# A change to a kernel

A Trainium2 kernel in raw Bass. Each change is traced through the code before it is run; then its result is given, and at the end why.

## The inputs

From the reference program:

~~~python
kernel_name = 'mk_xattn_seq_d4_seqx_r8_f4bdc3'
~~~

The reference program's inputs, by name, type and shape:

~~~text
x: float32 [64, 64, 256]
ctx_1024: float32 [64, 64, 128]
pos_1xS: int32 [1, 64]
mask_BxS2_bk0: bool [64, 64]
mask_BxS_ik0: int32 [64, 64]
L0_xattn_W_mem: float32 [256, 128]
L0_xattn_W_gate: float32 [256, 512]
L0_xattn_b_gate: float32 [256]
L0_xattn_norm_w: float32 [256]
L1_xattn_ln_q_g: float32 [256]
L1_xattn_ln_q_b: float32 [256]
L1_xattn_Wq: float32 [256, 1024]
L1_xattn_Wkv: float32 [128, 2048]
L1_xattn_Wo: float32 [1024, 256]
L1_xattn_attn_gate: float32 [1]
L1_xattn_ln_ff_g: float32 [256]
L1_xattn_ln_ff_b: float32 [256]
L1_xattn_W1: float32 [256, 1024]
L1_xattn_W2: float32 [1024, 256]
L1_xattn_ff_gate: float32 [1]
L2_xattn_ln_in_w: float32 [256]
L2_xattn_ln_post_attn_w: float32 [256]
L2_xattn_ln_post_cross_w: float32 [256]
L2_xattn_v_qkv: float32 [256, 768]
L2_xattn_l_qkv: float32 [256, 768]
L2_xattn_v_dense: float32 [256, 256]
L2_xattn_l_dense: float32 [256, 256]
L2_xattn_cq_w: float32 [256, 128]
L2_xattn_ckv_w: float32 [128, 256]
L2_xattn_cdense_w: float32 [128, 256]
L2_xattn_v_gate: float32 [256, 688]
L2_xattn_v_up: float32 [256, 688]
L2_xattn_v_down: float32 [688, 256]
L2_xattn_l_gate: float32 [256, 688]
L2_xattn_l_up: float32 [256, 688]
L2_xattn_l_down: float32 [688, 256]
L3_xattn_ln_in_w: float32 [256]
L3_xattn_ln_post_attn_w: float32 [256]
L3_xattn_ln_post_cross_w: float32 [256]
L3_xattn_v_qkv: float32 [256, 768]
L3_xattn_l_qkv: float32 [256, 768]
L3_xattn_v_dense: float32 [256, 256]
L3_xattn_l_dense: float32 [256, 256]
L3_xattn_cq_w: float32 [256, 128]
L3_xattn_ckv_w: float32 [128, 256]
L3_xattn_cdense_w: float32 [128, 256]
L3_xattn_v_gate: float32 [256, 688]
L3_xattn_v_up: float32 [256, 688]
L3_xattn_v_down: float32 [688, 256]
L3_xattn_l_gate: float32 [256, 688]
L3_xattn_l_up: float32 [256, 688]
L3_xattn_l_down: float32 [688, 256]
~~~

## The kernel

This version passes the check below. Parts that the changes do not touch are left out, as marked.

~~~python
from contextlib import ExitStack
import numpy as np
import concourse.bass as bass
from concourse import mybir
ALU = mybir.AluOpType
ACT = mybir.ActivationFunctionType
F32 = mybir.dt.float32
BF16 = mybir.dt.bfloat16
I32 = mybir.dt.int32
U8 = mybir.dt.uint8
AX_X = mybir.AxisListType.X
P = 128
B, S, D, E = 64, 64, 256, 128
# ... lines 14 to 19 left out
DT = D // P
H = 16
L1_HD, L1_INNER, L1_FF = 64, 1024, 1024
JT = L1_INNER // P
NF = L1_FF // P
HD, CHD = D // H, E // H
FF = 688
FT = -(-FF // P)
FR = FF - (FT - 1) * P
LATE = 48
NEG = -3.3e38
# ... lines 31 to 37 stand in the diff
PARTNER = [p + HD // 2 if p % HD < HD // 2 else p - HD // 2 for p in range(32)]
GAINS = ["L0_norm_w", "L0_b_gate", "L1_ln_q_g", "L1_ln_q_b", "L1_ln_ff_g", "L1_ln_ff_b",
         "L2_ln_in_w", "L2_ln_post_cross_w", "L2_ln_post_attn_w",
         "L3_ln_in_w", "L3_ln_post_cross_w", "L3_ln_post_attn_w"]
HALVED = (4, 5, 7, 8)
NORM_RUNS = [(n, h) for n in range(9) for h in range(2 if n in HALVED else 1)]
def norm_steps(n, at, h=0, gap=3.0):
# ... lines 45 to 48 left out
def l0_stage():
    steps = [(0, "load"), (0, "masks"), (0, "x", 0), (0.5, "x", 1), (1.0, "ctx"), (3.0, "mem", 0), (3.9, "mem", 1),
             (4.8, "memN", 0), (5.7, "memN", 1), (7.0, "scores", ("l0", 0)), (9.5, "prob", ("l0", 0)),
             (12.0, "trans", ("l0", 0)), (14.0, "l0pv", 0), (15.0, "l0pv", 1), (17.0, "gate", 0),
             (20.5, "gate", 1), (22.0, "fuse", 0), (24.0, "fuse", 1)]
    return steps + norm_steps(0, 26.0) + norm_steps(1, 36.0), 46.0
def l1_stage():
    steps = []
    for j in range(JT):
        at, e, key = 17.4 * (j // 2), j % 2, ("l1", 1, j)
        steps += [(at + 2.6 * e, "l1k", j), (at + 2.6 * e + 0.9, "l1q", j), (at + 5.5 + 4.0 * e, "l1v", j),
                  (at + 5.4 + 0.01 * e, "scores", key), (at + 8.0 + 3.5 * e, "prob", key), (at + 13.5 + 7.0 * e, "trans", key),
                  (at + 25.9 + 8.7 * e, "wo", j)]
        if e:
            steps.append((at + 22.1, "pv", key))
    end = 8.7 * JT
    steps = [step for step in steps if step[0] < end + 2.0]
    done = {step[1:] for step in steps}
    for j in range(JT):
        for k, (when, step) in enumerate(((0.5, ("trans", ("l1", 1, j))), (2.0, ("pv", ("l1", 1, j))), (5.0, ("wo", j)))):
            if step not in done and (step[0] != "pv" or j % 2):
                steps.append((end + when + 0.1 * j, *step))
# ... lines 71 to 78 left out
    at = 9.0
# ... lines 80 to 88 left out
        at = c * i + 1.5
# ... lines 90 to 94 left out
        at = c * (3 + 4 * h + 2.5) + 1.5 + 2.8
        steps += [(at, "dense", n, h), *norm_steps(3 * n - 2, at + 1.2, h, 2.0)[:2], (at + 2.4, "cq", n, h)]
    at = 8 * c + 1.5
# ... lines 98 to 120 left out
def phase(*lanes):
    tokens = []
    for s, turn, steps, *points in lanes:
        if 0 <= turn < TURNS:
            own, common = zip(*points)
            tokens += [(float(np.interp(when, own, common)), n, (step, s, turn, *where))
                       for n, (when, step, *where) in enumerate(sorted(steps, key=lambda v: v[0]))]
    return [(when, token) for when, _, token in sorted(tokens, key=lambda v: v[:2])]
BESIDE_ATTENTION = ((0, 0), (10, 9), (10.1, 28), (14, 50), (14.1, 51), (28, 66), (28.1, 92), (38.4, 106), (45, 110))
def first_use(token):
    return token[1:3] == (0, 0)
def attention_lane(n):
    return q_stage(n)[0] + [(when + q_stage(n)[1], *step) for when, *step in attention_stage(n)[0]]
def global_order():
    order = []
    def then(*lanes):
        start = max((when for when, _ in order), default=0.0)
        order.extend((start + when, token) for when, token in phase(*lanes))
    (l0, _), (l1, end), (f1, _), (finish, _) = l0_stage(), l1_stage(), f1_stage(), out_stage()
    then((0, 0, l0, (0, 0), (46, 46)), (1, 0, l0, (0, 8), (46, 54)))
    at = next(n for n, (_, token) in enumerate(order) if token == ("memN", 0, 0, 1))
    order.insert(at + 1, (order[at][0], ("table", 0, 0)))
    whole = ((0, 0), (110, 110))
    for turn in range(TURNS):
        lanes = [(0, turn, l1, (0, 0), (end, end)), (0, turn, f1, (0, end + 1), (32, end + 33))]
# ... lines 146 to 149 left out
        then((0, turn, attention_lane(2), *whole), (1, turn, l1, (0, 3), (end - 11, 80), (end, 92)), (1, turn, f1, (0, 92.5), (32, 125)))
# ... lines 151 to 153 left out
        then((1, turn, ffn_stage(3)[0], (0, 0), (45, 45)), (0, turn, finish, (0, 2), (3, 4)), (0, turn + 1, l0, (0, 5), (46, 46)))
    then((1, TURNS - 1, finish, (0, 0), (3, 3)))
    return [(when, token) for when, token in order if token[0] != "weigh" or first_use(token)]
LATE_AT = {3: 0, 5: 1, 6: 3, 8: 4}
# ... lines 158 to 164 stand in the diff
    n = where[0] if where else None
    def chain(*costs):
        return [(engine, cost, k - 1 if k else None) for k, (engine, cost) in enumerate(costs)]
    if step == "scores":
# ... lines 169 to 171 left out
        return chain(("PE", 0.02 if where[0][2] % 2 else {"l1": 2.0, "self": 1.35, "cross": 1.05}[kind]), *softmax)
    if step == "prob":
        return chain(("DVE", 0.85 if by_vector(where[0]) else 0.2), ("POOL", 0.6 if kind == "l0" else 1.05))
    if step == "trans":
        return chain(("PE", 0.25), ("ACT", 0.4)) if kind == "l0" else chain(("PE", 0.5), ("ACT", 0.55))
    if step == "pv":
        return chain(("PE", {"l1": 1.35, "self": 0.4, "cross": 0.75}[kind]), ("DVE", {"l1": 1.3, "self": 0.4, "cross": 0.25}[kind]))
# ... lines 179 to 182 left out
    if step == "spread":
        own = chain(("PE", 0.3 if n in HALVED else 0.45), ("DVE", {0: 1.5, 1: 2.45, 2: 2.45, 4: 0.95, 7: 0.95, 5: 1.15, 8: 1.15}.get(n, 1.75)))
        return own + [("POOL", 1.5 if n in HALVED else 2.15, 1)] if n in LATE_AT else own
    if step == "table":
        return [("DVE", 3.3, None), ("PE", 0.4, 0), ("ACT", 0.3, None), ("POOL", 0.1, 0)]
    if step == "rot":
        return [("DVE", 1.45, None), ("POOL", 2.4, None)]
    if step == "keys":
        return [("POOL", 2.15, None)]
    if step == "weigh":
        return [("POOL", 1.7, None)]
    if step == "u":
        return chain(*(() if where[1] == FT - 1 else (("PE", 2.2),)), ("DVE", 1.0), ("POOL", 1.4))
# ... lines 196 to 209 left out
def follows(step, turn, where):
    n, last = (where[0], where[-1]) if where else (None, None)
    norm = 3 * n - 3 if step in ("qk", "v") else None
    def of(engine, *names):
        return [(engine, turn, *name) for name in names if not isinstance(name[-1], int) or name[-1] >= 0]
# ... lines 215 to 217 left out
        before = [(None, turn - 1, "store"), (None, turn - 1, "u", 3, FT - 1)] if turn else []
        return of(None, ("load",)) + before
    if step in ("x", "ctx"):
# ... lines 221 to 223 left out
    if step in ("mem", "memN"):
        return of(None, ("x", 0), ("x", 1), ("ctx",))
    if step in ("scores", "prob", "trans", "pv"):
        key = where[0]
# ... lines 228 to 234 left out
        if step in ("trans", "prob"):
# ... lines 236 to 238 left out
        if key[0] == "l1":
            return of(None, ("l1k", key[2] | 1), ("l1q", key[2] | 1))
# ... lines 241 to 254 left out
    if step == "values":
        return of(None, ("cv", n)) + (of("PE", ("pv", ("cross", n, 2 * last - 3))) if last > 1 else [])
    if step == "weigh":
        return of("PE", ("g", n, last - 1)) if last else of("DVE", ("sums", 5 if n == 2 else 8, 0))
    if step == "g":
        return of(None, ("weigh", *where)) + of("DVE", ("spread", 5 if n == 2 else 8, 1)) + of(None, ("silu", n, last - 2)) + of("DVE", ("u", n, last - 2))
    if step == "u":
        return of(None, ("silu", *where)) + of("PE", ("down", n, last - 2)) + of("POOL", ("u", n, last - 2)) + (of("DVE", ("u", n, last - 1)) if last == FT - 1 else [])
    return {"l0pv": of(None, ("trans", ("l0", 0)), ("memN", 0), ("memN", 1)),
            "gate": of(None, ("l0pv", 0), ("l0pv", 1)), "fuse": of(None, ("gate", 0), ("gate", 1)),
# ... lines 265 to 271 stand in the diff
            "rope": of(None, ("rot", *where)), "cv": of(None, ("keys", n, 3)), "ck": of(None, ("keys", n, 3)) + of("PE", ("scores", ("self", n, 7))),
            "dense": of(None, ("pv", ("self", n, 4 * (last or 0) + 3))), "cq": of(None, ("dense", n, last)),
            "cdense": of(None, ("pv", ("cross", n, 4 * (last or 0) + 3)), ("dense", n, 1)), "silu": of(None, ("g", *where)),
            "down": of("DVE", ("u", *where)), "out": of(None, ("res3", 3)) + of("POOL", ("u", 3, FT - 1)), "store": of(None, ("out", 1))}[step]
# ... lines 276 to 280 left out
PAIRED = ("l1", "self", "cross")
TOGETHER = ("l1", "cross")
def product(key):
    return (*key[:2], key[2] | 1) if key[0] in TOGETHER else key
# ... lines 285 to 291 stand in the diff
    return step, None if step in SHARED else s, engine
def schedule(nominal):
    place = {token: when - (0.0 if token[0] in BULK else LEAD) for when, token in nominal}
    heads = {}
    for _, token in nominal:
        heads.setdefault((token[0], token[1]), []).append(token)
    for queue in heads.values():
        queue.reverse()
    left = {s: sorted((token for _, token in nominal if token[1] == s), key=lambda token: -place[token]) for s in range(STREAMS)}
    clock = {engine: 0.0 for engine in ("PE", "DVE", "ACT", "POOL", "SP")}
# ... lines 302 to 306 left out
    chunks = []
    holds, bank_of, held_by = [None] * (BANKS - 2) + [("table", 0, 0)] * 2, {}, {}
    def leave(token):
        if token is None:
            return 0.0
        step = token[0]
        if step == "sum":
            return over.get(({"wo": "res1", "w2": "res2", "down": "res3"}[token[2][0]], *token[2][1:]))
        if step == "table":
            return over.get(token)
        if step == "pv":
            return end.get(((*token[:3], product(token[3])), "DVE"))
        if step in ("spread", "scores"):
# ... lines 320 to 325 left out
    def inputs(token):
        if token not in ready_at:
# ... lines 328 to 344 left out
    def room(token):
        step, s, turn, *where = token
        key = where[0] if where else None
        if step == "weigh":
            return slot()
        if begins_chunk(token):
            there, free = slot(), banks(1)
            return None if there is None or free is None else max(there, free)
        if step in FILL_STEPS and parts(step, where)[0][0] == "PE":
# ... lines 354 to 372 left out
        if step in ("wo", "w2", "down"):
# ... lines 374 to 377 left out
    def banks(count):
        free = free_banks()
# ... lines 380 to 385 left out
    def later(token, engine):
# ... lines 387 to 392 left out
        if step == "trans":
# ... lines 394 to 397 left out
            return end[("pv", *unit[:2], product(unit[2])) if unit[2][0] != "l0" else ("l0pv", *unit[:2], 1), "PE"]
        return 0.0
    orders_set, number = set(), {}
    while True:
# ... lines 402 to 404 left out
        if not any(left.values()) and not any(waiting.values()):
            return orders, pauses, begin, end, bank_of, held_by, chunks
        horizon = min(place[tokens[-1]] for tokens in left.values() if tokens) + REACH if any(left.values()) else 0.0
        found = []
        for queue in heads.values():
            if queue and place[queue[-1]] < horizon:
                token = queue[-1]
                at = inputs(token)
                if at is not None:
                    free = room(token)
                    if free is not None:
                        for k, (engine, cost, follow) in enumerate(parts(token[0], token[3:])):
                            if follow is None:
                                found.append((max(at + HOP, free + HOP, clock[engine]), place[token], engine, token, k, at, free))
                                break
        for (_, _, engine), queue in waiting.items():
            if queue:
                token, k, at = queue[0]
                free = later(token, engine)
                if free is not None:
                    found.append((max(max(at, free) + HOP, clock[engine]), place[token], engine, token, k, at, 0.0))
        first = min(found)
        start, _, engine, token, k, at, free = min((f for f in found if f[2] == first[2] and f[0] <= first[0] + SLACK), key=lambda f: f[1])
        step, s, turn, *where = token
        pieces = parts(step, where)
# ... lines 430 to 436 stand in the diff
            for j, (other, _, follow) in enumerate(pieces):
                if follow is None and j != k:
                    waiting.setdefault(key_of(step, s, other), []).append((token, j, at))
            if engine == "PE":
                pauses[token] = int(max(0.0, at - max(clock["PE"], free)) / FILLER)
            if (step in FILL_STEPS or step == "trans") and engine == "PE":
                hold(token, free_banks()[0][1])
            if step == "scores":
                if where[0][0] not in PAIRED:
                    hold(token, free_banks()[0][1])
                elif where[0][2] % 2 == 0:
                    (_, one), (_, other) = free_banks()[:2]
# ... lines 449 to 451 left out
                units.append(token[1:])
            if step == "trans":
                number[token] = len(transposed)
                transposed.append(token[1:])
            if step == "pv":
                (_, one), *others = free_banks()
                hold(token, one)
                if where[0][0] == "l1":
# ... lines 460 to 462 left out
            if step in ("wo", "w2", "down"):
                use = accumulation(token)
                if use not in uses:
                    uses.append(use)
                    for m, (_, b) in enumerate(free_banks()[:2]):
# ... lines 468 to 470 left out
        orders[engine].append(token)
        begin[token, engine] = start
        clock[engine] = end[token, engine] = start + pieces[k][1]
        for j, (other, _, follow) in enumerate(pieces):
            if follow == k:
                waiting.setdefault(key_of(step, s, other), []).append((token, j, clock[engine]))
        if all((token, other) in end for other, _, _ in pieces):
            over[token] = max(end[token, other] for other, _, _ in pieces)
ORDER, PAUSES, BEGIN, END, BANK, HELD, CHUNK_USES = schedule(global_order())
BEFORE_TABLE = set(ORDER["PE"][:ORDER["PE"].index(("table", 0, 0)) + 1])
CHUNKS = {chunk: n for n, (chunk, _) in enumerate(CHUNK_USES)}
CHUNK_ENDS = [ends for _, ends in CHUNK_USES]
def transfers():
    found = [(BEGIN[token, "SP"], token) for token in ORDER["SP"] if token[0] == "store" or token[2]]
    for chunk, n in CHUNKS.items():
        found.append((END[CHUNK_ENDS[n - SLOTS], "PE"] if n >= SLOTS else -1.0, ("chunk", *chunk)))
    for token in ORDER["POOL"]:
        if token[0] == "weigh":
            found.append((END[token, "POOL"], ("keep", *token[1:])))
    return [token for _, token in sorted(found, key=lambda v: v[0])]
ORDER["SP"] = transfers()
def counted(*steps, engine="PE"):
    return [token for token in ORDER[engine] if token[0] in steps]
def numbered(tokens):
    return {token: n for n, token in enumerate(tokens)}
# ... lines 496 to 502 left out
PV = numbered(token[1:] for token in counted("pv"))
# ... lines 504 to 515 left out
        self.sem, self.per_turn = sem, per_turn
    def at(self, turn, count):
        return self.sem, turn * self.per_turn + count
class Stream:
    pass
def xattn_kernel(nc, a, out):
    ctx = ExitStack()
    scratch = nc.dram_tensor("differences", (2 * FT, P, 3, DT * P), F32).ap()
    def sb(name, shape, dt=F32):
        return ctx.enter_context(nc.sbuf_tensor(name, shape, dt))
    def pb(name):
        return ctx.enter_context(nc.psum_tensor(name, [P, T], F32))
    def sem(name):
        return ctx.enter_context(nc.semaphore(name))
    def pair(name, per_turn):
# ... lines 531 to 539 stand in the diff
        w_ckv[n] = sb(f"w{n}_ckv", [P, 2 * E])
        w_cdense[n] = sb(f"w{n}_cdense", [P, D])
        for e in "lv":
            w_qkv[n, e] = sb(f"w{n}_{e}_qkv", [P, DT, 3 * D])
            w_dense[n, e] = sb(f"w{n}_{e}_dense", [P, DT, D])
    w_ring = sb("w_ring", [P, SLOTS, 1536])
    gains = sb("gains", [P, len(GAINS), DT])
    small = sb("small", [P, 8])
# ... lines 548 to 550 left out
    ident = sb("ident", [P, P])
    rotate = sb("rotate", [P, P])
    ones = sb("ones", [P, P])
    cos_sin = sb("cos_sin", [P, 2, S])
    head_rows = sb("head_rows", [P, 2, 8], BF16)
    ident_bf = sb("ident_bf", [P, P], BF16)
    causal_bf = sb("causal_bf", [P, S], BF16)
    parity_bf = sb("parity_bf", [P, P], BF16)
    Ebuf = sb("Ebuf", [P, UNITS, T])
    PT = sb("PT", [P, PTS, T])
    sq = sb("sq", [P, DT, T])
    minus_max = sb("minus_max", [P, UNITS, 8])
    row_sum = sb("row_sum", [P, UNITS, 8])
    row_rcp = sb("row_rcp", [P, 3, 8])
# ... lines 565 to 568 left out
    for x in "ab":
        st = Stream()
        st.xT = sb(f"xT_{x}", [P, DT, T])
        st.ctxT = sb(f"ctxT_{x}", [P, T])
        st.xs = sb(f"xs_{x}", [P, 2, DT, T])
        st.xn, st.xv = st.xs[:, 0], st.xs[:, 1]
        st.masks = sb(f"masks_{x}", [P, 2, T], BF16)
        st.all, st.is_v = st.masks[:, 0, :], st.masks[:, 1, :]
        media = sb(f"media_{x}", [P, PAIRS * S // 2])
        st.media_bias = media[:, :].bitcast(BF16).rearrange("p (a s) -> p a s", s=S)
        raw = sb(f"media_raw_{x}", [2, PAIRS * S // 4])
        st.media_words = raw[:, :].bitcast(I32)
        st.media_raw = raw[:, :].bitcast(U8).rearrange("p (a s) -> p a s", s=S)
        norm = sb(f"norm_{x}", [P, 16])
        st.minus_half_var, st.rstd, st.step_a, st.step_b = (norm[:, k * PAIRS:(k + 1) * PAIRS] for k in range(4))
        st.arena = sb(f"arena_{x}", [P, 7168])
        def part(at, *shape, of=st.arena):
            v = of[:, at:at + int(np.prod(shape))]
# ... lines 587 to 593 left out
        st.x_raw = part(A_VS, PAIRS, D)
        st.ctx_raw = part(A_VS + 1024, PAIRS, E)
        st.types_raw = st.arena[:, A_VS + 1536:A_VS + 2048].bitcast(I32)
        st.memT = part(A_QK, DT, T)
        st.memN = part(A_QK + 1024, 2, 2, D)
        st.l1_k = part(A_K, 4, T)
        st.l1_v = part(A_QK, 2, G, 2, S)
        st.l1_q = part(A_VS, 4, T)
        st.l1_att = st.xv
        st.l1_hid = part(A_K, 3, T)
        st.kbd = part(A_K, 2, 2, 8 * S)
        st.v_self = part(A_VS, G, 8, 32)
        st.v_cross = part(A_VC, 2, 2, 8, 32)
        st.qk = part(A_QK, 4, T)
        st.silu_g = part(A_K, 2, T)
        st.hid_l = part(A_K + 1024, 2, T)
        st.hid_v = part(A_QK, 2, T)
        st.g_copy = part(A_QK + 1024, 2, T)
        st.out_rows = part(A_K, PAIRS, D)
        streams.append(st)
    banks = [pb(f"bank{k}") for k in range(BANKS)]
    first = banks[-2:]
# ... lines 616 to 622 stand in the diff
    scaled, summed, rcp_ready, probs_ready = sem("scaled"), sem("summed"), sem("rcp_ready"), sem("probs_ready")
    pt_full, pt_ready, pv_done = sem("pt_full"), sem("pt_ready"), sem("pv_done")
    sq_ready, sq_added = sem("sq_ready"), sem("sq_added")
    loaded = pair("loaded", 64)
# ... lines 627 to 638 left out
    l1_k_ready, l1_v_ready, l1_q_ready = pair("l1_k_ready", JT), pair("l1_v_ready", JT), pair("l1_q_ready", JT)
    o_taken = pair("o_taken", JT + 24)
    wo_done, hid_ready, w2_done = pair("wo_done", JT), pair("hid_ready", NF), pair("w2_done", NF)
# ... lines 642 to 647 left out
    kept = [sem(f"kept{k}") for k in range(SLOTS)]
# ... lines 649 to 651 left out
    def full(token):
        return proj_full[FILL[token] % 2]
    def filled(token):
        return full(token), FILL[token] // 2 + 1
    def emptied(token):
# ... lines 657 to 670 left out
        last = where[-1] if where else 0
# ... lines 672 to 686 left out
        if step in ("cv", "ck"):
# ... lines 688 to 694 left out
        if step in ("g", "u"):
# ... lines 696 to 700 left out
        return {"mem": mem_ready, "memN": memN_ready, "l0pv": l0_ctx_ready, "gate": gate_ready, "l1k": l1_k_ready,
                "l1v": l1_v_ready, "l1q": l1_q_ready, "l1h": hid_ready, "out": out_ready}[step][s].at(turn, last + 1)
    def pt_freed(unit):
        s, turn, key = unit
        if key[0] == "l0":
            return filled(("l0pv", s, turn, 1))
        return pv_done, PV[s, turn, product(key)] + 1
    def taken(use):
        s, turn, key = use
        if key[0] == "l1":
            return o_taken[s].at(turn, key[2] + 1)
        return o_taken[s].at(turn, JT + 12 * (key[1] - 2) + (8 if key[0] == "cross" else 0) + key[2] + 1)
# ... lines 713 to 718 stand in the diff
        before = [c for c, k in CHUNKS.items() if c[0] == "ffn" and first_use(c) and k <= m and k % SLOTS == m % SLOTS]
        return kept[m % SLOTS], sum(16 * (3 if c[4] == FT - 1 else 1) for c in before)
    def rarer(v, j):
        if j < FT - 1:
            return [v]
        return [v[:, m, :].rearrange("p (k n) -> p k n", k=DT)[:, :, 0:FR] for m in range(2)] + [v[0:FR, 2, :]]
    def chunk(*key):
# ... lines 726 to 731 stand in the diff
        return ring.rearrange("p (a e c) -> p a e c", a=3, e=2)[:, :, 1, :]
    def ffn_weights(ring):
        v = ring[:, 0:1024].rearrange("p (w k n) -> p w k n", w=4, k=DT)
        return ({"g": {"l": v[:, 0], "v": v[:, 1]}, "u": {"l": v[:, 2], "v": v[:, 3]}},
                {"l": ring[:, 1024:1280], "v": ring[:, 1280:1536]})
# ... lines 737 to 766 left out
    with nc.Block() as block:
        @block.sync
        def _(q):
# ... lines 770 to 782 left out
            def tiles(v):
                return v.rearrange("(t p) n -> p t n", p=P)
            def resident(k, dst, src):
                q.dma_start(dst, src).then_inc(w_loaded[k], 16)
            def load_chunk(*key):
                ring, _ = chunk(*key)
# ... lines 789 to 801 stand in the diff
                    q.dma_start(w_1, tiles(a["L1_W1"])[:, :, 2 * c * P:2 * (c + 1) * P]).then_inc(here, 16)
                    q.dma_start(w_2, tiles(a["L1_W2"])[:, 2 * c:2 * c + 2, :]).then_inc(here, 16)
                    return
                layer, j = key[3:]
                rows = P if j < FT - 1 else FR
                into, down = ffn_weights(ring)
                if not first_use(key):
                    q.wait_ge(*kept_at(layer, j))
                    for dst, src in zip(rarer(rare_share(ring), j), rarer(scratch[FT * (layer - 2) + j], j)):
                        q.dma_start(dst, src).then_inc(here, 16)
                for e in "lv" if first_use(key) else "l":
                    q.dma_start(into["g"][e][:, :, 0:rows], tiles(a[f"L{layer}_{e}_gate"])[:, :, j * P:j * P + rows]).then_inc(here, 16)
                    q.dma_start(into["u"][e][:, :, 0:rows], tiles(a[f"L{layer}_{e}_up"])[:, :, j * P:j * P + rows]).then_inc(here, 16)
                    q.dma_start(down[e][0:rows, :], a[f"L{layer}_{e}_down"][j * P:j * P + rows, :]).then_inc(here, 16)
            load(0, 0)
# ... lines 817 to 828 stand in the diff
                for e in "lv":
                    resident(n, w_qkv[n, e][:, :, :], tiles(a[f"L{n}_{e}_qkv"]))
                    for t in range(2):
                        rows = a[f"L{n}_{e}_dense"][t * P:(t + 1) * P, :].rearrange("(k p) n -> p k n", p=P // 2)
                        resident(n, w_dense[n, e][64 * t:64 * t + 64, :, :], rows)
                resident(n, w_cq[n][:, :, :], tiles(a[f"L{n}_cq_w"]))
                resident(n, w_ckv[n][:, :], a[f"L{n}_ckv_w"])
                resident(n, w_cdense[n][:, :], a[f"L{n}_cdense_w"])
            for step, *where in ORDER["SP"][SLOTS:]:
                if step == "load":
                    load(*where)
                elif step == "chunk":
                    load_chunk(*where)
                elif step == "keep":
                    n, j = where[2:]
                    ring, _ = chunk("ffn", *where)
                    q.wait_ge(weighed, FT * (n - 2) + j + 1)
                    for dst, src in zip(rarer(scratch[FT * (n - 2) + j], j), rarer(rare_share(ring), j)):
                        q.dma_start(dst, src).then_inc(kept_at(n, j)[0], 16)
                elif step == "store":
# ... lines 849 to 858 left out
        def _(pe):
# ... lines 860 to 865 left out
            def fill(token):
                if HELD[token] is not None:
                    pe.wait_ge(*emptied(HELD[token]))
                pause(token, bank(token))
                return bank(token)
# ... lines 871 to 1005 left out
            def stages(every):
                for token in ORDER["PE"]:
# ... lines 1008 to 1017 left out
                    if step == "x":
# ... lines 1019 to 1023 left out
                        last.then_inc(full(token), 1)
                    if step == "ctx":
# ... lines 1026 to 1028 left out
                        last.then_inc(full(token), 1)
                    if step == "mem":
                        m = where[0]
                        b = fill(token)
                        if turn == 0:
                            pe.wait_ge(w_loaded[0], 32)
                        pe.wait_ge(*xT_loaded[s].at(turn, 3))
                        mm(b[:, :], w_mem[:, m * P:(m + 1) * P], st.ctxT[:, :], start=True, stop=True).then_inc(full(token), 1)
                    if step == "memN":
# ... lines 1038 to 1044 left out
                        last.then_inc(full(token), 1)
# ... lines 1046 to 1051 left out
                    if step == "l0pv":
# ... lines 1053 to 1062 left out
                        last.then_inc(full(token), 1)
                    if step == "gate":
                        m = where[0]
                        b = fill(token)
# ... lines 1067 to 1071 left out
                        last.then_inc(full(token), 1)
                    if step == "mean":
                        b = fill(token)
# ... lines 1075 to 1080 left out
                        last.then_inc(full(token), 1)
                    if step == "sums":
                        n, h = where
                        b = fill(token)
# ... lines 1085 to 1088 left out
                        last.then_inc(full(token), 1)
                    if step == "spread":
                        n, h = where
                        b = fill(token)
                        pe.wait_ge(*rstd_ready[s].at(turn, RUN[n, h] + 1))
                        for t in range(2 if n in HALVED else PAIRS):
                            column = st.rstd[:, 2 * h + t:2 * h + t + 1]
                            last = nc.tensor.transpose(b[:, t * P:(t + 1) * P], column.broadcast_to([P, P]), ident[:, :])
# ... lines 1097 to 1116 stand in the diff
                        j = where[0]
                        b = fill(token)
# ... lines 1119 to 1132 stand in the diff
                        j = where[0]
                        ring, there = chunk("f1", s, turn, j // 2)
                        b = fill(token)
                        if j == 0:
                            pe.wait_ge(*xn_ready[s].at(turn, XN_AT[2] + DT))
                        if j % 2 == 0:
                            pe.wait_ge(*there)
                        for k in range(DT):
                            last = mm(b[:, :], f1_weights(ring)[0][:, k, j % 2 * P:(j % 2 + 1) * P], st.xn[:, k, :],
                                      start=(k == 0), stop=(k == DT - 1))
                        last.then_inc(full(token), 1)
                    if step == "w2":
                        j = where[0]
                        ring, _ = chunk("f1", s, turn, j // 2)
                        pe.wait_ge(*hid_ready[s].at(turn, j + 1))
                        acc = accumulate(token, j == 0)
                        for m in range(DT):
                            last = mm(acc[m][:, :], f1_weights(ring)[1][:, j % 2, m * P:(m + 1) * P], st.l1_hid[:, j % 3, :],
                                      start=(j == 0), stop=(j == NF - 1))
                        last.then_inc(w2_done[s].sem, 1)
                    if step == "qk":
                        n, i = where
                        b = fill(token)
# ... lines 1156 to 1158 left out
                        if i == 0:
                            ready_l = [xn_ready[s].at(turn, XN_AT[3 * n - 3] + k + 1) for k in range(DT)]
                            ready_v = [xv_late[s].at(turn, LATE_AT[3 * n - 3] + 1)]
                            if every:
                                ready_v.append(xv_early[s].at(turn, LATE_AT[3 * n - 3] + 1))
                        at = (i // 2) * P + (D if i % 2 == 0 else 0)
                        experts(b[:, :], [w_qkv[n, "l"][:, k, at:at + P] for k in range(DT)],
                                [w_qkv[n, "v"][:, k, at:at + P] for k in range(DT)],
                                [st.xn[:, k, :] for k in range(DT)], [st.xv[:, k, :] for k in range(DT)], every,
                                ready_l, ready_v).then_inc(full(token), 1)
                    if step == "v":
# ... lines 1170 to 1177 left out
                        last.then_inc(full(token), 1)
                    if step == "cv":
# ... lines 1180 to 1186 left out
                        last.then_inc(full(token), 1)
                    if step == "ck":
                        n = where[0]
                        b = fill(token)
                        mm(b[:, :], w_ckv[n][:, 0:E], st.ctxT[:, :], start=True, stop=True).then_inc(full(token), 1)
                    if step == "dense":
# ... lines 1193 to 1201 left out
                        last.then_inc(full(token), 1)
                    if step == "cq":
# ... lines 1204 to 1208 left out
                        last.then_inc(full(token), 1)
                    if step == "cdense":
# ... lines 1211 to 1216 left out
                        last.then_inc(full(token), 1)
                    if step in ("g", "u"):
                        n, j = where
                        rows = P if j < FT - 1 else FR
                        ring, there = chunk("ffn", s, turn, n, j)
                        w = ffn_weights(ring)[0][step]
                        b = fill(token)
                        if step == "g":
                            pe.wait_ge(*((weighed, FT * (n - 2) + j + 1) if first_use(token) else there))
# ... lines 1226 to 1241 left out
                        last.then_inc(full(token), 1)
                    if step == "down":
                        n, j = where
                        rows = P if j < FT - 1 else FR
                        ring, _ = chunk("ffn", s, turn, n, j)
                        w = ffn_weights(ring)[1]
                        pe.wait_ge(*h_ready[s].at(turn, FT * (n - 2) + j + 1))
                        acc = accumulate(token, j == 0)
# ... lines 1250 to 1263 left out
                    if step == "out":
# ... lines 1265 to 1272 left out
                        last.then_inc(full(token), 1)
# ... lines 1274 to 1283 left out
        def _(act):
# ... lines 1285 to 1302 left out
            for token in ORDER["ACT"]:
# ... lines 1304 to 1312 left out
                if step == "ctx":
                    act.wait_ge(*filled(token))
                    A(st.ctxT[:, :], bank(token)[:, :], ACT.Copy).then_inc(xT_loaded[s].sem, 1)
                if step == "mem":
# ... lines 1317 to 1319 left out
                    A(st.memT[:, where[0], :], bank(token)[:, :], ACT.Identity, scale=D ** -0.5).then_inc(mem_ready[s].sem, 1)
# ... lines 1321 to 1356 left out
                if step == "gate":
# ... lines 1358 to 1361 left out
                    A(st.xn[:, m, :], bank(token)[:, :], ACT.Tanh, scale=0.5, bias=gain("L0_b_gate", m)).then_inc(gate_ready[s].sem, 1)
# ... lines 1363 to 1380 left out
                if step == "l1k":
# ... lines 1382 to 1384 left out
                    if j >= 4:
                        act.wait_ge(scores_ready, UNIT[s, turn, ("l1", 1, (j - 4) | 1)] + 1)
                    act.wait_ge(*filled(token))
                    A(st.l1_k[:, j % 4, :], bank(token)[:, :], ACT.Copy).then_inc(l1_k_ready[s].sem, 1)
                if step == "l1q":
                    j = where[0]
                    act.wait_ge(*filled(token))
                    A(st.l1_q[:, j % 4, :], bank(token)[:, :], ACT.Identity, scale=L1_HD ** -0.5).then_inc(l1_q_ready[s].sem, 1)
# ... lines 1393 to 1466 left out
        def _(dve):
# ... lines 1468 to 1481 left out
            for token in ORDER["DVE"]:
# ... lines 1483 to 1518 left out
                if step == "masks":
                    same = by_batch(st.xn[:, 0, :])
                    dve.wait_ge(*loaded[s].at(turn, 64))
                    V.tensor_scalar(st.xn[:, 0, :], st.types_raw, 1.0, None, ALU.is_equal).then_inc(mask_step[s].sem, 1)
# ... lines 1523 to 1612 left out
                if step == "spread":
# ... lines 1614 to 1626 left out
                    if n in (1, 2):
                        for m in range(DT):
                            dve.wait_ge(*normed[s].at(turn, STEP_AT[n] + m + 1))
                            shift = gain("L1_ln_q_b" if n == 1 else "L1_ln_ff_b", m)
                            V.tensor_scalar(st.xn[:, m, :], st.xn[:, m, :], shift, None, ALU.add).then_inc(xn_ready[s].sem, 1)
                    if n in LATE_AT:
                        dve.wait_ge(*xn_ready[s].at(turn, XN_AT[n] + 2 * h + 2))
                        V.tensor_tensor(late(st.xv[:, :, at]), late(st.xn[:, :, at]), late(both(st.is_v[:, at])), ALU.mult).then_inc(xv_late[s].sem, 1)
                if step == "l1v":
                    j, b = where[0], bank(token)
                    if j == 0:
                        dve.wait_ge(*filled(("l0pv", s, turn, 1)))
                    if j >= 4:
                        dve.wait_ge(pv_done, PV[s, turn, ("l1", 1, j // 2 * 2 - 3)] + 1)
# ... lines 1641 to 1644 left out
                if step == "pv":
                    key = where[0]
                    if key[0] == "l1":
                        dve.wait_ge(pv_done, PV[s, turn, key] + 1)
                        for j in (key[2] - 1, key[2]):
                            if j >= 2:
                                dve.wait_ge(*wo_done[s].at(turn, j - 1))
                            V.tensor_copy(st.l1_att[:, j % 2, :], bank((step, s, turn, (*key[:2], j)))[:, :]).then_inc(o_taken[s].sem, 1)
# ... lines 1653 to 1663 left out
                if step in ("res1", "res2"):
                    k = 0 if step == "res1" else 1
                    if k == 0:
                        dve.wait_ge(*wo_done[s].at(turn, JT))
# ... lines 1668 to 1670 left out
                        V.scalar_tensor_tensor(out=st.xT[:, m, :], in0=sums(("wo" if k == 0 else "w2", s, turn))[m][:, :], scalar=gate_scalars[:, k:k + 1],
                                               in1=st.xT[:, m, :], op0=ALU.mult, op1=ALU.add).then_inc(res_done[s].sem, 1)
# ... lines 1673 to 1724 left out
        def _(pool):
# ... lines 1726 to 1728 left out
            for token in ORDER["POOL"]:
# ... lines 1730 to 1740 left out
                if step == "zero_s":
                    pool.wait_ge(*wo_done[s].at(turn, JT))
                    G_.memset(st.arena[:, A_VS:A_VS + 2048], 0.0).then_inc(v_zeroed[s].sem, 1)
                    if turn == 0 and s == 0:
                        for n in (2, 3):
                            pool.wait_ge(w_loaded[n], 16 * 9)
# ... lines 1747 to 1781 left out
                if step == "weigh":
                    n, j = where
                    rows = P if j < FT - 1 else FR
                    ring, there = chunk("ffn", s, turn, n, j)
                    into, down = ffn_weights(ring)
                    pool.wait_ge(*there)
# ... lines 1788 to 1808 left out
def kernel(**inputs):
# ... lines 1810 to 1812 left out
    rows = {"x": np.asarray(inputs["x"]).reshape(B * S, D), "ctx": np.asarray(inputs["ctx_1024"]).reshape(B * S, E),
            "types": np.asarray(inputs["mask_BxS_ik0"]).reshape(B * S), "positions": np.asarray(inputs["pos_1xS"]),
            "media_mask": np.ascontiguousarray(inputs["mask_BxS2_bk0"]).view(np.int32),
            "L0_W_memT": np.asarray(inputs["L0_xattn_W_mem"]).T, "L0_W_gateT": np.asarray(inputs["L0_xattn_W_gate"]).T}
# ... lines 1817 to 1822 stand in the diff
    for j in range(P):
        turn[j + half if j % HD < half else j - half, j] = -1.0 if j % HD < half else 1.0
    rows["c_rotate"] = turn
    lane = np.arange(P)
    rows["c_head_rows"] = np.stack([lane[:, None] // HD == np.arange(8), (lane[:, None] % 64) // CHD == np.arange(8)], 1).astype(np.float32)
    rows["c_self_sum"] = (np.arange(32)[None, :] // 16 == lane[:, None] // 64).astype(np.float32)
    rows["c_cross_sum"] = (np.arange(48)[None, :] // 8 == 2 + lane[:, None] // 64).astype(np.float32)
    rows["c_causal"] = np.where(np.arange(S)[None, :] <= (lane % S)[:, None], 0.0, NEG).astype(np.float32)
    inv = (1.0 / np.float32(10000.0) ** (np.arange(0, HD, 2, dtype=np.float32) / np.float32(HD))).astype(np.float32)
    angle = np.outer(np.arange(S, dtype=np.float32), inv)[:, (lane % HD) % half]
    rows["c_cos_sin"] = np.concatenate([np.cos(angle), np.sin(angle)], 1).astype(np.float32)
    rows["c_index"] = np.arange(S, dtype=np.float32)[:, None]
    rows["c_parity"] = (lane[None, :] // 64 == np.arange(2)[:, None]).astype(np.float32)
    arrays, args = {}, {}
    for name, v in rows.items():
        arrays[f"in_{name}"] = np.ascontiguousarray(v)
        args[name] = nc.dram_tensor(f"in_{name}", v.shape, mybir.dt.from_np(v.dtype), kind="ExternalInput").ap()
    out = nc.dram_tensor("out_x", (B * S, D), F32, kind="ExternalOutput").ap()
    xattn_kernel(nc, args, out)
    r = _run(nc, [arrays], core_ids=[0])
    return r.results[0]["out_x"].reshape(B, S, D)
~~~

## The check

Each version is built for the chip and then run in the instruction-level simulator with its race detector on. The run must end, and the outputs must be finite and agree with the reference within bounds. A version can fail by a data race, a semaphore race, a deadlock, NaN or inf, wrong values, a read of memory that it has not written, or a refusal by the build. The simulator fills memory that was never written with NaN and refuses most reads of bytes that still belong to an earlier tile.

## Change 1, to the kernel above

~~~diff
--- before.py
+++ after.py
@@ -31,7 +31,7 @@
 EPS_RMS, EPS_LN = 1e-6, 1e-5
 RSQRT_UNIT = 1.5 ** (1 / 7)
 RSQRT_SEED = float(0x5F3759DF - (1 << 30) - 3843802)
-SLOTS = 4
+SLOTS = 8
 UNITS = 4
 PTS = 4
 BANKS = 8
@@ -158,7 +158,7 @@
 FILL_STEPS = ("x", "ctx", "mem", "memN", "l0pv", "gate", "mean", "sums", "spread", "l1k", "l1v", "l1q", "l1h",
               "qk", "v", "cv", "ck", "cq", "dense", "cdense", "g", "u", "out")
 FILLER, HOP, SLACK, LEAD, REACH = 0.3, 0.2, 0.1, 10.0, 80.0
-LOADED = 10.0
+LOADED = 6.0
 BULK = ("g", "silu", "u", "down", "l1h", "w2")
 def parts(step, where):
     kind = where[0][0] if where and isinstance(where[0], tuple) else None
@@ -265,7 +265,7 @@
             "mean": of(None, ("spread", 0, 0) if n == 1 else ("res1",)), "sums": of(None, ("squares", *where)),
             "spread": of(None, ("sums", *where)),
             "l1k": of(None, ("ctx",)) + (of("PE", ("scores", ("l1", 1, (last - 4) | 1))) if last is not None and last > 3 else []),
-            "l1v": of("PE", ("l0pv", 1)) + (of("PE", ("pv", ("l1", 1, last // 2 * 2 - 3))) if last is not None and last > 3 else []),
+            "l1v": of("PE", ("l0pv", 1), ("l1k", (last or 0) // 2 * 2)) + (of("PE", ("pv", ("l1", 1, last // 2 * 2 - 3))) if last is not None and last > 3 else []),
             "l1q": of(None, ("spread", 1, 0), ("l1k", last)), "wo": of(None, ("pv", ("l1", 1, (last or 0) | 1))), "res1": of(None, ("wo", JT - 1)),
             "zero_s": of("PE", ("wo", JT - 1)), "res2": of(None, ("w2", NF - 1)), "l1h": of(None, ("spread", 2, 0)) + of("PE", ("w2", (last or 0) - 3)),
             "w2": of(None, ("l1h", last)), "res3": of(None, ("down", n, FT - 1)), "rot": of(None, ("qk", *where), ("rope", n, (last or 0) - 2)),
@@ -285,7 +285,7 @@
 def begins_pair(key):
     return key[0] in TOGETHER and key[2] % 2 == 0
 def begins_chunk(token):
-    return token[0] == "g" and not first_use(token) or token[0] == "l1h" and token[3] % 2 == 0
+    return token[0] == "g" and not first_use(token) or token[0] in ("l1k", "l1h") and token[3] % 2 == 0
 def accumulation(token):
     return token[:3] + (token[3:4] if token[0] == "down" else ())
 def key_of(step, s, engine):
@@ -430,7 +430,9 @@
         if pieces[k][2] is None and token not in orders_set:
             orders_set.add(token)
             heads[step, s].pop()
-            if step == "l1h" and where[0] % 2 == 0:
+            if step == "l1k" and where[0] % 2 == 0:
+                chunks.append((("l1", s, turn, where[0] // 2), ("wo", s, turn, where[0] + 1)))
+            elif step == "l1h" and where[0] % 2 == 0:
                 chunks.append((("f1", s, turn, where[0] // 2), ("w2", s, turn, where[0] + 1)))
             elif step == "weigh" or begins_chunk(token):
                 chunks.append((("ffn", s, turn, *where), ("down", s, turn, *where)))
@@ -531,9 +533,6 @@
         return [Signal(sem(f"{name}_{x}"), per_turn) for x in "ab"]
     w_mem = sb("w_mem", [P, D])
     w_gate = sb("w_gate", [P, 2 * DT, D])
-    w_q = sb("w_q", [P, DT, L1_INNER])
-    w_kv = sb("w_kv", [P, 2 * L1_INNER])
-    w_o = sb("w_o", [P, JT, D])
     w_qkv, w_dense, w_cq, w_ckv, w_cdense = ({} for _ in range(5))
     for n in (2, 3):
         w_cq[n] = sb(f"w{n}_cq", [P, DT, E])
@@ -616,7 +615,7 @@
     s_ident, s_const, s_setup, s_table = sem("s_ident"), sem("s_const"), sem("s_setup"), sem("s_table")
     s_types, s_early, s_blank = sem("s_types"), sem("s_early"), sem("s_blank")
     s_tanh, s_tiled = sem("s_tanh"), sem("s_tiled")
-    w_loaded = {k: sem(f"w_{k}_loaded") for k in (0, 1, 2, 3)}
+    w_loaded = {k: sem(f"w_{k}_loaded") for k in (0, 2, 3)}
     chunk_loaded = [sem(f"chunk{k}_loaded") for k in range(SLOTS)]
     proj_full = [sem(f"proj{i}_full") for i in range(2)]
     scores_ready, maxed, lowered, exped = sem("scores_ready"), sem("maxed"), sem("lowered"), sem("exped")
@@ -713,6 +712,8 @@
     def sums(token):
         return [banks[BANK["sum", m, accumulation(token)]] for m in range(DT)]
     def loads(key):
+        if key[0] == "l1":
+            return 1
         return 2 if key[0] == "f1" else 6 if first_use(key) or key[4] == FT - 1 else 4
     def kept_at(n, j):
         m = CHUNKS["ffn", 0, 0, n, j]
@@ -726,6 +727,11 @@
         n = CHUNKS[key]
         count = sum(16 * loads(c) for c, m in CHUNKS.items() if m <= n and m % SLOTS == n % SLOTS)
         return w_ring[:, n % SLOTS, :], (chunk_loaded[n % SLOTS], count)
+    def l1_weights(s, turn, j):
+        ring, there = chunk("l1", s, turn, j // 2)
+        v = ring.rearrange("p (i e n) -> p i e n", i=6, e=2)
+        return {"k": v[:, 0, j % 2], "v": v[:, 1], "q": ring[:, 512:1024].rearrange("p (k e n) -> p k e n", k=DT, e=2)[:, :, j % 2],
+                "o": ring[:, 1024:1536].rearrange("p (e d) -> p e d", e=2)[:, j % 2]}, there
     def f1_weights(ring):
         return (ring[:, 0:512].rearrange("p (k n) -> p k n", k=DT), ring[:, 512:1024].rearrange("p (t d) -> p t d", t=2))
     def rare_share(ring):
@@ -789,13 +795,18 @@
                 n = CHUNKS[key]
                 if n >= SLOTS:
                     step, s, turn, *where = CHUNK_ENDS[n - SLOTS]
-                    if step == "w2":
+                    if step == "wo":
+                        q.wait_ge(*wo_done[s].at(turn, where[0] + 1))
+                    elif step == "w2":
                         q.wait_ge(*w2_done[s].at(turn, where[0] + 1))
                     else:
                         q.wait_ge(*down_done[s].at(turn, FT * (where[0] - 2) + where[1] + 1))
                     if step == "down" and first_use(CHUNK_ENDS[n - SLOTS]):
                         q.wait_ge(*kept_at(*where))
                 here = chunk_loaded[n % SLOTS]
+                if key[0] == "l1":
+                    q.dma_start(ring, a["L1_parts"].rearrange("(c p) n -> c p n", p=P)[key[3]]).then_inc(here, 16)
+                    return
                 if key[0] == "f1":
                     c = key[3]
                     w_1, w_2 = f1_weights(ring)
@@ -817,12 +828,6 @@
             resident(0, w_mem[:, :], a["L0_W_memT"])
             resident(0, w_gate[:, :, :], tiles(a["L0_W_gateT"]))
             load(1, 0)
-            resident(1, w_kv[:, :], a["L1_Wkv"])
-            resident(1, w_q[:, :, :], tiles(a["L1_Wq"]))
-            for t in range(2):
-                for e in range(2):
-                    rows = a["L1_Wo"].rearrange("(j t e d) n -> t e d j n", t=2, e=2, d=L1_HD)[t, e]
-                    resident(1, w_o[64 * (t ^ e):64 * (t ^ e) + 64, e:JT:2, :], rows)
             for token in ORDER["SP"][:SLOTS]:
                 load_chunk(*token[1:])
             for n in (2, 3):
@@ -1097,20 +1102,19 @@
                         last.then_inc(full(token), 1)
                     if step == "l1k":
                         j = where[0]
-                        b = fill(token)
-                        if turn == 0 and j == 0:
-                            pe.wait_ge(w_loaded[1], 96)
-                        mm(b[:, :], w_kv[:, j * P:(j + 1) * P], st.ctxT[:, :], start=True, stop=True).then_inc(full(token), 1)
+                        w, there = l1_weights(s, turn, j)
+                        b = fill(token)
+                        if j % 2 == 0:
+                            pe.wait_ge(*there)
+                        mm(b[:, :], w["k"], st.ctxT[:, :], start=True, stop=True).then_inc(full(token), 1)
                     if step == "l1v":
                         j = where[0]
-                        b = fill(token)
-                        if turn == 0 and j == 0:
-                            pe.wait_ge(w_loaded[1], 96)
+                        w, _ = l1_weights(s, turn, j)
+                        b = fill(token)
                         for c in range(G // 2):
                             n = j % 2 * (G // 2) + c
                             for t in range(2):
-                                at = L1_INNER + (j // 2 * 2 + t) * P
-                                last = mm(b[64 * t:64 * t + 64, c * P:(c + 1) * P], st.ctxT[:, n * S:(n + 1) * S], w_kv[:, at:at + P],
+                                last = mm(b[64 * t:64 * t + 64, c * P:(c + 1) * P], st.ctxT[:, n * S:(n + 1) * S], w["v"][:, t, :],
                                           start=True, stop=True)
                         last.then_inc(full(token), 1)
                     if step == "l1q":
@@ -1119,14 +1123,14 @@
                         if j == 0:
                             pe.wait_ge(*xn_ready[s].at(turn, XN_AT[1] + DT))
                         for k in range(DT):
-                            last = mm(b[:, :], w_q[:, k, j * P:(j + 1) * P], st.xn[:, k, :], start=(k == 0), stop=(k == DT - 1))
+                            last = mm(b[:, :], l1_weights(s, turn, j)[0]["q"][:, k, :], st.xn[:, k, :], start=(k == 0), stop=(k == DT - 1))
                         last.then_inc(full(token), 1)
                     if step == "wo":
                         j = where[0]
                         pe.wait_ge(*o_taken[s].at(turn, j + 1))
                         acc = accumulate(token, j == 0)
                         for m in range(DT):
-                            last = mm(acc[m][:, :], w_o[:, j, m * P:(m + 1) * P], st.l1_att[:, j % 2, :],
+                            last = mm(acc[m][:, :], l1_weights(s, turn, j)[0]["o"][:, m * P:(m + 1) * P], st.l1_att[:, j % 2, :],
                                       start=(j == 0), stop=(j == JT - 1))
                         last.then_inc(wo_done[s].sem, 1)
                     if step == "l1h":
@@ -1817,6 +1821,11 @@
     for name, v in inputs.items():
         if "_xattn_" in name and name not in ("L0_xattn_W_mem", "L0_xattn_W_gate"):
             rows[name.replace("_xattn_", "_")] = np.asarray(v)
+    k, v = np.split(np.asarray(inputs["L1_xattn_Wkv"]), 2, axis=1)
+    per_pair = [w.reshape(-1, P, JT // 2, 2 * P).transpose(2, 1, 0, 3).reshape(JT // 2, P, -1) for w in (k, v, np.asarray(inputs["L1_xattn_Wq"]))]
+    w_o = np.asarray(inputs["L1_xattn_Wo"]).reshape(JT // 2, 2, 2, L1_HD, D)
+    w_o = np.stack([w_o[:, :, 0], w_o[:, ::-1, 1]], 3).reshape(JT // 2, P, 2 * D)
+    rows["L1_parts"] = np.concatenate([*per_pair, w_o], 2).reshape(JT // 2 * P, -1)
     rows["c_ident"] = np.eye(P, dtype=np.float32)
     half = HD // 2
     turn = np.zeros((P, P), np.float32)
~~~

### Trace

1. Diff in order.
 - `SLOTS` 4 to 8: `w_ring`, `chunk_loaded`, `kept`, the prefix `ORDER["SP"][:SLOTS]`, and every `n - SLOTS`.
 - `LOADED` 10.0 to 6.0: a scheduling estimate.
 - `l1v` also follows PE `l1k` of its even j.
 - `begins_chunk` and `chunks.append`: an even `l1k` opens chunk ("l1", s, turn, j//2), ended by `wo` j+1.
 - `w_q`, `w_kv`, `w_o` and semaphore `w_loaded[1]` go.
 - `loads` gives 1 for l1; `l1_weights` gives views of the slot.
 - `load_chunk` waits `wo_done` for a slot last used by l1, and issues one DMA for an l1 chunk.
 - The resident L1 loads go; `l1k`, `l1v`, `l1q`, `wo` read the ring.
 - The host builds `L1_parts`.

2. Space. The ring grows by 4 × 1536 × 4 = 24,576 B per partition. Removed: `w_q` 2×1024×4 = 8192, `w_kv` 2048×4 = 8192, `w_o` 8×256×4 = 8192, together 24,576. Net change is 0. Semaphores: +4 `chunk_loaded`, +4 `kept`, −1. The total cannot be formed; the Trainium skill's overview gives 256 per core.

3. Are the host columns those the views expect? Wk [128,1024] reshapes to (1,128,4,256), giving 256 columns per pair; Wv the same; Wq [256,1024] gives (4,128,2,256), so 512 columns as (k e n). Wo reshapes to (4, t, e, 64, 256). The old load put row (j,t,e,d) at half `t ^ e`, block 2j+e. The new one puts e=0 at half t; with `::-1`, e=1 at half 1−t. Stacking at axis 3 gives (c, h, d, e, n). Total columns 256+256+512+512 = 1536. Views: k at 0:256, v at 256:512 (`v[:, 1]`), q at 512:1024, o at 1024:1536. Values agree, and each weight operand is a [128,128] SBUF slice as before.

4. Who writes the bytes before the first read? Even `l1k` has `pe.wait_ge(*there)`. Chunk 0 carries one DMA, so its count is 16. Odd `l1k` follows on the same queue of heads. `l1q` follows `("l1k", last)`. `l1v` has no wait of its own, but `of("PE", ("l1v"...` is now preceded by `("l1k", (last or 0) // 2 * 2)`: for j=0 and 1 that is l1k 0, for j=7 it is l1k 6. `wo` comes after `pv`. The new edge covers the removed `w_loaded[1]` wait.

5. Correction of a quotation in step 4: the line is `"l1v": of("PE", ("l0pv", 1), ("l1k", (last or 0) // 2 * 2))`. The conclusion stands.

6. Is a slot overwritten while PE reads it? The loader waits `wo_done[s].at(turn, where[0] + 1)`, with where[0] = j+1; chunk 0 gives 2, chunk 3 gives 8. Per turn `wo` increments 8 times. The Trainium skill's TensorE page states that matmuls start and complete in program order, so the l1k, l1v and l1q reads before that `wo` are finished. Closed.

7. Is the SP prefix right? Chunks with n < 8 sort at −1.0, ahead of everything with a time ≥ 0. By nominal order they would be the s0 l1 chunks 0..3 and f1 chunks 4..7. None waits. Closed.

8. Can an SP wait stand ahead of what satisfies it, now that chunks load 8 ahead? In `load_chunk` a chunk that is not a first use does `q.wait_ge(*kept_at(layer, j))`. The increment on `kept` comes from the "keep" DMA, issued by the same SP queue, at sort time `END[token, "POOL"]` of `weigh` (layer, j). The chunk itself sorts at `END[CHUNK_ENDS[n - SLOTS], "PE"]`. Nothing in `transfers` puts the keep first; only the two times do.

9. Number the chunks of turn 0. Lines 151 to 153 are left out, but the printed phases place s1's l1 and f1 beside s0's attention 2, and s1's FFN 3 last. With FT = 6: s0 l1 0-3, s0 f1 4-7, s1 l1 8-11, s1 f1 12-15, s0 ffn2 16-21, s1 ffn2 22-27, s0 ffn3 28-33, s1 ffn3 34-39. The alternation in 151 to 153 is an inference from stage order. The distance from (0,0,n,j) to (1,0,n,j) is then 6.

10. Before the change, chunk 34 waited for the end of 30, which is `down` of s0 layer 3, j=2. That comes after `weigh` of j=0, since `weigh` is ordered before its own `g`, and `g` 0 before `g` 2. So keep(3,0) always preceded it. In general n−4 = m+2, later than m.

11. After the change n−8 = m−2, earlier than m. Chunk 35 = ("ffn",1,0,3,1) sorts at END of chunk 27's `down`, s1 layer 2, j=5. It waits for keep(3,1), at END of `weigh` (3,1), which follows `of("PE", ("g", n, last - 1))`, that is g(s0,3,0). That g follows DVE `spread` 8,1, the last norm of s0's attention 3, and `weigh` adds 1.7. By the phases, s1's last `down` of layer 2 is nominally before the next phase with g(3,0); both are in `BULK`, so neither gets the lead. The down thus has the earlier place. When it ends first, SP reaches chunk 35, waits on `kept` for (3,1), and the keep is behind it on the same queue.

12. Test the same at layer 2. Chunk 23 sorts at the end of s1's w2 j=7; it needs keep(2,1), after g(s0,2,0). The f1 lane runs nominally to 125 and attention ends before that, so g may be early here; either order is possible. Chunk 22 needs keep(2,0), whose `weigh` follows only `sums` 5,0, and sorts at s1 w2 j=5: also a matter of times. For j = 2..5, chunk 22+j sorts at down(2, j−2) and needs weigh(2, j), after g(j−1): close as well. All 12 pairs must come out right.

13. Could `slot()` or `room` prevent it? `slot` is left out, but it is consulted when a chunk's `g`, `l1k`, `l1h` or `weigh` is placed; the DMA's place in SP comes only from the printed `transfers`. A later `g` for s1 does not move its chunk later. So the suspicion is not closed by a printed line.

14. Consequence of a wrong order: SP stands at `kept` for good; later chunks, keeps, loads and stores are never issued. PE then waits on `chunk_loaded`, and the run cannot end. DMA completion does not help, as the keep is not issued.

15. Remaining places. `kept_at` and `chunk(*key)` both use `% SLOTS`, consistently with 8; a reload after a first use still waits `kept`. `chunk_loaded` increments of chunk n+8 come after the end signal of chunk n, hence after its waits: no semaphore race. The unused `L1_Wkv`, `L1_Wq`, `L1_Wo` inputs are only declared.

16. Weighing: data layout, space and slot reuse hold. The one fault found is the SP order of chunk against keep, since look-ahead 8 exceeds the distance 6 between the streams. It depends on modelled times, but twelve pairs must all fall well and (3,1) points the wrong way. The forecast is a deadlock.

Verdict before the run: it deadlocks (chance of passing: 27 in 100).

### Result

The version deadlocked.

~~~text
DeadlockException: Deadlock detected!
simulate(): machine quiescent with 41 timeline(s) still parked — deadlock:
  core 0 I-157: parked on SemWait { wait: SyncWait { sync_type: semaphore, id: 236, ant_name: Some("kept1"), wait_mode: sem_ge_imm, wait_value: Some(16), wait_reg: None }, receive_overhead_ns: 0 }
  core 0 I-18732: parked on SemWait { wait: SyncWait { sync_type: semaphore, id: 234, ant_name: Some("weighed"), wait_mode: sem_ge_imm, wait_value: Some(5), wait_reg: None }, receive_overhead_ns: 29 }
  core 0 I-32567: parked on SemWait { wait: SyncWait { sync_type: semaphore, id: 130, ant_name: Some("pt_full"), wait_mode: sem_ge_imm, wait_value: Some(43), wait_reg: None }, receive_overhead_ns: 4 }
  core 0 I-38407: parked on SemWait { wait: SyncWait { sync_type: semaphore, id: 129, ant_name: Some("probs_ready"), wait_mode: sem_ge_imm, wait_value: Some(43), wait_reg: None }, receive_overhead_ns: 7 }
[cut]
~~~

## Trying a fix

Step 8 found it; step 12 has the likely pair. `kept1` at 16 parks SP, likely on chunk 23 ahead of keep(2,1), chunk 17. The message's `weighed` at 5 is g(2,4), likely starved of its chunk behind. A chunk that reloads shares must sort after their keep.

~~~diff
--- before.py
+++ after.py
@@ -486,5 +486,8 @@
     found = [(BEGIN[token, "SP"], token) for token in ORDER["SP"] if token[0] == "store" or token[2]]
     for chunk, n in CHUNKS.items():
-        found.append((END[CHUNK_ENDS[n - SLOTS], "PE"] if n >= SLOTS else -1.0, ("chunk", *chunk)))
+        at = END[CHUNK_ENDS[n - SLOTS], "PE"] if n >= SLOTS else -1.0
+        if chunk[0] == "ffn" and not first_use(chunk):
+            at = max(at, END[("weigh", 0, 0, *chunk[3:]), "POOL"] + HOP)
+        found.append((at, ("chunk", *chunk)))
     for token in ORDER["POOL"]:
         if token[0] == "weigh":
~~~

Every reload now sorts `HOP` after the `weigh` that its keep follows, so no tie puts it first, in either layer. A slot's reuse after a first `down` already sorts after that `weigh`. Space and counts stay the same. A delayed chunk must still precede its `g`, which the phases place much later. The risk is a second fault, a race or wrong value in the new L1 ring, that the deadlock hid. Chance of passing: 82 in 100.

The patched version passed the check.

The pass bears out the rule that a reload sorts after its keep. It does not confirm the pair: chunks 17 and 23 rest on step 9's guess at left-out lines, and so does the remark that the phases place a delayed chunk's `g` much later. The patched version was not run on a chip. The patch cures the fault: `END` of `weigh` bounds the reload's place, and `HOP` only breaks the tie. No other printed place needs mending.

## Why change 1 failed

A wait on the SP queue holds back all that SP issues later, so a DMA on SP whose increment the wait needs has to stand ahead of it. The code gives this rule: the keeps and the reloads share SP, and `transfers()` fixes their order. Before the change the kernel passed, so each keep stood ahead of its reload; by step 9's inferred distance of 6, the look-ahead of 4 was short enough for that. A chip would hang too, since the order is fixed in the program.

The trace in hindsight. The forecast was right. Step 8 decided it, step 9 gave the distance, steps 10 and 11 compared it with the look-ahead, and step 12 named the layer-2 pairs.

Step 11 picks "keep(3,1)": by the trace's own numbers that is chunk 29, so `kept5`, with wait value 48 + 16 = 64. That does not fit the message, which fits a pair of step 12. Step 16 repeats it with "(3,1) points the wrong way". SP stopped at another wait, so the run does not show the order of that pair.

Step 14, "PE then waits on `chunk_loaded`": a first-use g waits `weighed`, and that is the wait the message shows.

Step 10 uses the new numbers for the old kernel, which had no L1 chunks. Without the eight of turn 0, its chunks 34 and 30 would be 26 and 22; the distances that it compares stay the same.

Step 9 rested on left-out lines 151 to 153. Its numbering would load chunk 20 before chunk 23, so it does not explain why weigh(2,4) is missing. The result settles step 13's doubt: no left-out line kept the order. The patched version puts it into `transfers()`.

To carry over. When a change can move transfers within a DMA queue, as a deeper ring does here, check each wait on that queue: every transfer of the same queue that must run before the wait can be satisfied, directly or through an engine, has to stand ahead of it.
